# A change to a kernel

A Trainium2 kernel in raw Bass. Each change is traced through the code before it is run; then its result is given, and at the end why.

## The inputs

From the reference program:

~~~python
kernel_name = 'mk_metaformer_d1_conv_nchw512_r4_ecfa96'
~~~

The reference program's inputs, by name, type and shape:

~~~text
x: float32 [4, 128, 16, 16]
L0_conv_norm_g: float32 [128]
L0_conv_norm_b: float32 [128]
L0_conv_in_proj_w: float32 [128, 32]
L0_conv_conv_w: float32 [64, 4]
L0_conv_conv_b: float32 [64]
L0_conv_x_proj_w: float32 [34, 64]
L0_conv_dt_proj_w: float32 [64, 2]
L0_conv_dt_proj_b: float32 [64]
L0_conv_A_log: float32 [64, 16]
L0_conv_D_param: float32 [64]
L0_conv_out_proj_w: float32 [32, 64]
L0_conv_proj_w: float32 [128, 128]
L0_conv_proj_b: float32 [128]
L0_conv_skip_scale: float32 [1]
L0_ffn_router_w: float32 [16, 128]
L0_ffn_gate_w: float32 [16, 128, 256]
L0_ffn_up_w: float32 [16, 128, 256]
L0_ffn_down_w: float32 [16, 256, 128]
~~~

## The kernel

This version passes the check below.

~~~python
from contextlib import ExitStack
import numpy as np
import concourse.bass as bass
from concourse import mybir
P = 128
BATCH, C, T = 4, 128, 256
CHUNKS, DM, DI = 4, 32, 64
PAIRS = CHUNKS // 2
NS = 16
RANK = 2
TAPS = 4
E, F = 16, 256
FH = F // P
HALVES = 2
N = BATCH * T // HALVES
GROUPS = HALVES * PAIRS
DTK = 2 * RANK + 1
LN2 = float(np.log(2.0))
LOG1P = (2.00000001, 0.66666317, 0.40024839, 0.27961494, 0.28174741)
BLK = N // P
EPS_IN, EPS = 1e-6, 1e-5
WCH = 2
CHUNKS_W = 2 * E // WCH
SCAN0, SCAN1 = 0, PAIRS * NS
STEPS = GROUPS * NS
POOL0 = 3 * NS
POOL_SLOTS = 20
PIECES = 9
F32, F32R, U32 = mybir.dt.float32, mybir.dt.float32r, mybir.dt.uint32
ALU, ACT = mybir.AluOpType, mybir.ActivationFunctionType
COLS = {}
_at = 0
for _name, _width in (("norm_g", 1), ("norm_b", 1), ("proj_b", 1), ("skip", 1), ("conv_w", TAPS), ("conv_b", 1),
                      ("D", 1), ("A_log", NS), ("in_x", P), ("in_z", P), ("bc", P), ("dt_in", 2 * RANK),
                      ("dt_out", P), ("out", 2 * DM), ("proj", P), ("router", E)):
    COLS[_name] = (_at, _at + _width)
    _at += _width
NPACK = _at
def build(nc, x, params, gate_w, up_w, down_w, out):
    with ExitStack() as ctx:
        def sb(name, shape, dt=F32):
            return ctx.enter_context(nc.sbuf_tensor(name, shape, dt))
        bank = [ctx.enter_context(nc.psum_tensor(f"bank{i}", [P, N], F32)) for i in range(8)]
        DECAY = (0, 1)
        STATE_SUM = (7, 6, 7)
        BACK = ((4, 5, 6), (0, 1, 2))
        YSUM, SPREAD = 6, 7
        def b_bank(k):
            return (2, 5)[k % 2] if k < SCAN1 - 2 else 2
        def c_bank(k):
            return (3, 4)[k % 2] if k < SCAN1 - 2 else 3
        def gate_bank(k, f):
            return 0 if k >= E and f else 4
        def up_bank(k, f):
            return 1 if k >= E and f else 5
        X = sb("X", [P, HALVES, N])
        par = sb("par", [P, NPACK])
        W_hi = [sb("Wg_hi", [P, E, F], F32R), sb("Wu_hi", [P, E, F], F32R)]
        W_lo = [sb("Wg_lo", [P, E, F], F32R), sb("Wu_lo", [P, E, F], F32R)]
        Wd = sb("Wd", [P, E, FH, C])
        mean_w = sb("mean_w", [P, P])
        var_in_w = sb("var_in_w", [P, P])
        cst = sb("cst", [P, 4])
        ident = sb("ident", [P, P])
        iota_e = sb("iota_e", [P, BLK, E])
        sel = sb("sel", [P, NS, P], F32R)
        sel_e = sb("sel_e", [P // 2, E, P], F32R)
        A = sb("A", [P, NS])
        xm = sb("xm", [P, HALVES, N])
        sq = sb("sq", [P, HALVES, N])
        chk = sb("chk", [P, HALVES, N])
        xc = sb("xc", [P, GROUPS, N])
        zs = sb("zs", [P, GROUPS, N])
        dt = sb("dt", [P, GROUPS, N])
        dtx = sb("dtx", [P, GROUPS, N])
        BC = sb("BC", [P, GROUPS, N], F32R)
        y = sb("y", [P, GROUPS, N])
        ring = sb("ring", [P, 3 + 2 + 2 + 3, N])
        u, Bs, h, hc = ring[:, 0:3], ring[:, 3:5], ring[:, 5:7], ring[:, 7:10]
        L = sb("L", [P, BLK, E])
        top = sb("top", [P, BLK, 8])
        topi = sb("topi", [P, BLK, 8], U32)
        topf = sb("topf", [P, BLK, 2])
        w01 = sb("w01", [P, BLK, 2])
        e1 = sb("e1", [P, BLK, 1])
        oh = sb("oh", [P, 2, BLK, E])
        cpad = sb("cpad", [P, BLK, P // 2])
        CE = sb("CE", [P // 2, HALVES, N], F32R)
        tn_hi = sb("tn_hi", [P, HALVES, N], F32R)
        tn_lo = sb("tn_lo", [P, HALVES, N], F32R)
        xs_hi = sb("xs_hi", [P, 2, N], F32R)
        xs_lo = sb("xs_lo", [P, 2, N], F32R)
        xs = xc[:, 0, :]
        th = dt[:, 0:FH]
        hid = (y[:, 0:FH], zs[:, 0:FH])
        tn = xm
        dtr = ring[0:DTK, 5:5 + GROUPS]
        lr = ring[:, 0:GROUPS]
        lw = dtx
        sel_tmp = y[:].rearrange("p g n -> p (g n)")
        sel_e_tmp = dt[0:64].rearrange("p g n -> p (g n)")
        stage = (ring[:, 4], ring[:, 9])
        eps_in, eps, zero, mln2 = (cst[:, i:i + 1] for i in range(4))
        def p(name):
            a, b = COLS[name]
            return par[:, a:b]
        names = ("x_in0 x_in1 par_in wd_in const0 const1 ident_r sel0 sel1 sel_r sele_r A_r cen_r sq_r mean_r var_r ln_r "
                 "rstd_r norm_r chk_r xi_r z_r conv_r xc_r zs_r bc_r dtraw_r dtr_r dtp_r bch_r bcl_r abs_r lz_r lw_r "
                 "lq_r lp_r dt_r dtx_r pB pC Bs_r dA_r u_r scan_r hc_r red_r acc_r yg_r y_r op_r y2_r y3_r "
                 "pj_r x1_r tn_r tnh_r tnl_r lg_r L_r top_r topi_r topf_r dif_r ex_r sum_r w0_r w1_r eq_r ow_r ce_r "
                 "tr_r ceh_r cel_r ceb_r xs_r xsh_r xsl_r g_r up_r th_r m_r hid_r yd_r res_r out_d "
                 "w_hi w_lo").split() + [f"w_in{c}" for c in range(CHUNKS_W)]
        S = {n: ctx.enter_context(nc.semaphore(n)) for n in names}
        def acc_count(k):
            return sum(1 for i in range(POOL0, k) if i % NS)
        def beside(slot):
            steps = [i for i in range(POOL_SLOTS) if i % 5 != 4]
            if slot in steps:
                return POOL0 + steps.index(slot)
            return STEPS if slot == POOL_SLOTS else None
        def back_pieces(e):
            first = POOL_SLOTS // FH + 1
            i, room = e - first, E - first
            return range(PIECES * i // room, PIECES * (i + 1) // room) if i >= 0 else ()
        block = ctx.enter_context(nc.Block())
        @block.sync
        def _(sp):
            for hb in range(HALVES):
                sp.dma_start(X[:, hb, :].rearrange("p (b t) -> p b t", t=T),
                             x[2 * hb:2 * hb + 2].rearrange("b c t -> c b t")).then_inc(S[f"x_in{hb}"], 16)
            for c in range(CHUNKS_W):
                if c >= 2:
                    sp.wait_ge(S["w_lo"], c - 1)
                src = (gate_w, up_w)[c * WCH // E][c * WCH % E:c * WCH % E + WCH]
                sp.dma_start(stage[c % 2].rearrange("p (e f) -> p e f", f=F), src.rearrange("e h f -> h e f"))\
                    .then_inc(S[f"w_in{c}"], 16)
                if c == 3:
                    sp.dma_start(Wd[:], down_w.rearrange("e (f p) h -> p e f h", p=P)).then_inc(S["wd_in"], 16)
            for hb in range(HALVES):
                sp.wait_ge(S["res_r"], hb + 1)
                sp.dma_start(out[2 * hb:2 * hb + 2].rearrange("b c t -> c b t"),
                             X[:, hb, :].rearrange("p (b t) -> p b t", t=T)).then_inc(S["out_d"], 16)
            sp.wait_ge(S["out_d"], 16 * HALVES)
        @block.gpsimd
        def _(pool):
            g = nc.gpsimd
            g.memset(mean_w[:], 1.0 / C).then_inc(S["const0"], 1)
            g.memset(var_in_w[:], (1.0 + EPS) / C).then_inc(S["const0"], 1)
            for i, value in enumerate((EPS_IN * EPS, EPS, 0.0, -LN2)):
                g.memset(cst[:, i:i + 1], value).then_inc(S["const0"], 1)
            g.memset(sel_tmp, 0.0).then_inc(S["sel0"], 1)
            pool.wait_ge(S["sel0"], 1)
            for q in range(4):
                v = sel_tmp[32 * q:32 * q + 32, :].rearrange("r (s j d) -> r s j d", s=NS, j=2)
                g.affine_select(out=v, in_=v, compare_op=ALU.not_equal, fill=1.0, base=0,
                                pattern=[[-1, NS], [-NS, 2], [0, DI]], channel_multiplier=1).then_inc(S["sel1"], 1)
            pool.wait_ge(S["sel1"], 4)
            g.memset(dtr, 1.0).then_inc(S["const1"], 1)
            g.memset(cpad[:], 0.0).then_inc(S["const1"], 1)
            g.iota(iota_e[:], pattern=[[0, BLK], [1, E]], base=0, channel_multiplier=0,
                   allow_small_or_imprecise_dtypes=True).then_inc(S["const1"], 1)
            g.memset(ident[:], 0.0).then_inc(S["sel0"], 1)
            pool.wait_ge(S["sel0"], 2)
            g.affine_select(out=ident[:], in_=ident[:], compare_op=ALU.not_equal, fill=1.0, base=0,
                            pattern=[[-1, P]], channel_multiplier=1).then_inc(S["ident_r"], 1)
            g.memset(sel_e_tmp, 0.0).then_inc(S["sel0"], 1)
            pool.wait_ge(S["sel0"], 3)
            for part in range(2):
                v = sel_e_tmp[32 * part:32 * part + E, :].rearrange("r (e m) -> r e m", e=E)
                g.affine_select(out=v, in_=v, compare_op=ALU.not_equal, fill=0.5, base=0,
                                pattern=[[-1, E], [0, P]], channel_multiplier=1).then_inc(S["sel1"], 1)
            pool.wait_ge(S["sel1"], 6)
            def split_rest(c):
                pool.wait_ge(S["w_hi"], c + 1)
                w, es = c * WCH // E, slice(c * WCH % E, c * WCH % E + WCH)
                g.tensor_tensor(W_lo[w][:, es], stage[c % 2].rearrange("p (e f) -> p e f", f=F),
                                W_hi[w][:, es].bitcast(F32), ALU.subtract).then_inc(S["w_lo"], 1)
            for c in range(CHUNKS_W):
                split_rest(c)
            for gr in range(GROUPS):
                pool.wait_ge(S["dt_r"], gr + 1)
                g.tensor_tensor(dtx[:, gr, :], dt[:, gr, :], xc[:, gr, :], ALU.mult).then_inc(S["dtx_r"], 1)
            def scan_input(k):
                pool.wait_ge(S["Bs_r"], k + 1)
                if k >= 3:
                    pool.wait_ge(S["scan_r"], 2 * (k - 2))
                g.tensor_tensor(u[:, k % 3], dtx[:, k // NS, :], Bs[:, k % 2], ALU.mult).then_inc(S["u_r"], 1)
            def add_state(k):
                if k > POOL0:
                    pool.wait_ge(S["hc_r"], k + 1)
                    pool.wait_ge(S["acc_r"], acc_count(k))
                    g.tensor_tensor(y[:, k // NS, :], y[:, k // NS, :], hc[:, k % 3], ALU.add).then_inc(S["acc_r"], 1)
            def split_scaled(k):
                pool.wait_ge(S["xsh_r"], k + 1)
                if k >= 2:
                    pool.wait_ge(S["up_r"], FH * (k - 1))
                g.tensor_tensor(xs_lo[:, k % 2, :], xs, xs_hi[:, k % 2, :].bitcast(F32), ALU.subtract)\
                    .then_inc(S["xsl_r"], 1)
            pool.wait_ge(S["dtx_r"], GROUPS)
            for k in range(SCAN0, POOL0):
                scan_input(k)
            split_scaled(0)
            for slot in range(FH * E):
                k = beside(slot)
                if k is not None:
                    if k < STEPS:
                        scan_input(k)
                    add_state(k - 1)
                if slot % FH == 0 and slot // FH + 1 < E:
                    split_scaled(slot // FH + 1)
            for e in range(E):
                split_scaled(E + e)
        @block.scalar
        def _(act):
            a = nc.scalar
            act.dma_start(par[:], params).then_inc(S["par_in"], 16)
            a.preload_act_table_set("natural_log_exp_and_others")
            act.wait_ge(S["par_in"], 16)
            act.wait_ge(S["const0"], 6)
            a.activation(A[:], p("A_log"), ACT.Exp, bias=zero).then_inc(S["A_r"], 1)
            def square(hb, n):
                act.wait_ge(S["cen_r"], n + 1)
                a.activation(sq[:, hb, :], xm[:, hb, :], ACT.Square, bias=zero).then_inc(S["sq_r"], 1)
            def inverse_std(hb, n, b, bias):
                act.wait_ge(S["var_r"], n + 1)
                a.activation(sq[:, hb, :], bank[b][:], ACT.Ln, bias=bias).then_inc(S["ln_r"], 1)
                act.wait_ge(S["ln_r"], n + 1)
                a.activation(sq[:, hb, :], sq[:, hb, :], ACT.Exp, scale=-0.5, bias=zero).then_inc(S["rstd_r"], 1)
            def round_weights(c):
                act.wait_ge(S[f"w_in{c}"], 16)
                w, es = c * WCH // E, slice(c * WCH % E, c * WCH % E + WCH)
                a.activation(W_hi[w][:, es], stage[c % 2].rearrange("p (e f) -> p e f", f=F), ACT.Copy)\
                    .then_inc(S["w_hi"], 1)
            for hb in range(HALVES):
                square(hb, hb)
            for hb in range(HALVES):
                inverse_std(hb, hb, 2 + hb, eps_in)
            a.preload_act_table_set("silu_and_others")
            round_weights(0)
            round_weights(1)
            for gr in range(GROUPS):
                act.wait_ge(S["z_r"], gr + 1)
                a.activation(zs[:, gr, :], bank[gr][:], ACT.Silu, bias=zero).then_inc(S["zs_r"], 1)
            for gr in range(GROUPS):
                act.wait_ge(S["conv_r"], TAPS * GROUPS - GROUPS + gr + 1)
                a.activation(xc[:, gr, :], y[:, gr, :], ACT.Silu, bias=p("conv_b")).then_inc(S["xc_r"], 1)
            a.preload_act_table_set("sigmoid_and_others")
            for c in range(2, 8):
                round_weights(c)
            act.wait_ge(S["const1"], 3)
            for gr in range(GROUPS):
                act.wait_ge(S["dtraw_r"], gr + 1)
                a.activation(dtr[0:2 * RANK, gr, :], bank[gr][0:2 * RANK, :], ACT.Copy).then_inc(S["dtr_r"], 1)
                act.wait_ge(S["bc_r"], gr + 1)
                a.activation(BC[:, gr, :], bank[4 + gr][:], ACT.Copy).then_inc(S["bch_r"], 1)
            for gr in range(GROUPS):
                act.wait_ge(S["dtp_r"], gr + 1)
                act.wait_ge(S["sele_r"], 1)
                a.activation(dt[:, gr, :], bank[gr][:], ACT.Abs, bias=zero).then_inc(S["abs_r"], 1)
                act.wait_ge(S["abs_r"], gr + 1)
                a.activation(dt[:, gr, :], dt[:, gr, :], ACT.Sigmoid, scale=-1.0, bias=mln2).then_inc(S["lz_r"], 1)
                act.wait_ge(S["lz_r"], gr + 1)
                a.activation(lw[:, gr, :], dt[:, gr, :], ACT.Square, bias=zero).then_inc(S["lw_r"], 1)
            a.preload_act_table_set("natural_log_exp_and_others")
            for c in range(8, CHUNKS_W):
                round_weights(c)
            def copy_b(k):
                act.wait_ge(S["pB"], k + 1)
                if k >= 2:
                    act.wait_ge(S["u_r"], k - 1)
                a.activation(Bs[:, k % 2], bank[b_bank(k)][:], ACT.Copy).then_inc(S["Bs_r"], 1)
            def decay(k):
                if k >= 2:
                    act.wait_ge(S["scan_r"], 2 * (k - 1))
                s = k % NS
                a.activation(bank[DECAY[k % 2]][:], dt[:, k // NS, :], ACT.Exp, scale=A[:, s:s + 1], bias=zero)\
                    .then_inc(S["dA_r"], 1)
            def scan_step(k):
                decay(k)
                if k + 2 < STEPS:
                    copy_b(k + 2)
            act.wait_ge(S["A_r"], 2)
            act.wait_ge(S["dt_r"], GROUPS)
            act.wait_ge(S["w_lo"], CHUNKS_W)
            copy_b(0)
            copy_b(1)
            for k in range(SCAN0, SCAN1):
                scan_step(k)
            def back(hb, i):
                bk = BACK[hb]
                if i == 2:
                    square(hb, HALVES + 2 * hb)
                if i in (3, 6):
                    a.preload_act_table_set("natural_log_exp_and_others")
                if i == 3:
                    inverse_std(hb, HALVES + 2 * hb, bk[2], eps)
                if i == 5:
                    square(hb, HALVES + 2 * hb + 1)
                if i == 6:
                    inverse_std(hb, HALVES + 2 * hb + 1, bk[2], eps)
                    act.wait_ge(S["tn_r"], hb + 1)
                    a.activation(tn_hi[:, hb, :], tn[:, hb, :], ACT.Copy).then_inc(S["tnh_r"], 1)
                if i == 7:
                    act.wait_ge(S["dif_r"], hb + 1)
                    a.activation(e1[:], e1[:], ACT.Exp, bias=zero).then_inc(S["ex_r"], 1)
                if i == 8:
                    act.wait_ge(S["tr_r"], BLK * (hb + 1))
                    a.activation(CE[:, hb, :], bank[bk[1]][0:64, :], ACT.Copy).then_inc(S["ceh_r"], 1)
            def round_scaled(k):
                act.wait_ge(S["xs_r"], k + 1)
                if k >= 2:
                    act.wait_ge(S["up_r"], FH * (k - 1))
                a.activation(xs_hi[:, k % 2, :], xs, ACT.Copy).then_inc(S["xsh_r"], 1)
            def gate_tanh(k, f):
                act.wait_ge(S["g_r"], FH * k + f + 1)
                if k:
                    act.wait_ge(S["hid_r"], FH * (k - 1) + f + 1)
                a.activation(th[:, f, :], bank[gate_bank(k, f)][:], ACT.Tanh, scale=0.5, bias=zero).then_inc(S["th_r"], 1)
            for k in range(SCAN1, POOL0):
                scan_step(k)
                if k % 2:
                    back(0, (k - SCAN1) // 2)
            back(0, PIECES - 1)
            a.preload_act_table_set("exp_and_others")
            round_scaled(0)
            for k in range(HALVES * E):
                for f in range(FH):
                    gate_tanh(k, f)
                    j = beside(FH * k + f)
                    if j is not None and j < STEPS:
                        scan_step(j)
                    if f == 0 and k + 1 < HALVES * E and k != E - 1:
                        round_scaled(k + 1)
                if k < E:
                    for i in back_pieces(k):
                        back(1, i)
                if k == E - 1:
                    round_scaled(E)
        @block.vector
        def _(dve):
            v = nc.vector
            def centre(hb, n, b, src):
                dve.wait_ge(S["mean_r"], n + 1)
                v.tensor_tensor(xm[:, hb, :], src, bank[b][:], ALU.subtract).then_inc(S["cen_r"], 1)
            def scale(hb, n, name="norm_r"):
                dve.wait_ge(S["rstd_r"], n + 1)
                v.tensor_tensor(xm[:, hb, :], xm[:, hb, :], sq[:, hb, :], ALU.mult).then_inc(S[name], 1)
            for hb in range(HALVES):
                centre(hb, hb, hb, X[:, hb, :])
            dve.wait_ge(S["sel1"], 4)
            v.tensor_copy(sel[:].rearrange("p s m -> p (s m)"), sel_tmp).then_inc(S["sel_r"], 1)
            dve.wait_ge(S["A_r"], 1)
            v.tensor_scalar(A[:], A[:], -1.0, None, ALU.mult).then_inc(S["A_r"], 1)
            for hb in range(HALVES):
                scale(hb, hb)
            dve.wait_ge(S["par_in"], 16)
            for hb in range(HALVES):
                dve.wait_ge(S["norm_r"], hb + 1)
                v.tensor_scalar(chk[:, hb, :], xm[:, hb, :], p("norm_g"), p("norm_b"), ALU.mult, ALU.add)\
                    .then_inc(S["chk_r"], 1)
            dve.wait_ge(S["sel_r"], 1)
            cw = COLS["conv_w"][0]
            for tap in range(TAPS):
                for gr in range(GROUPS):
                    w = par[:, cw + TAPS - 1 - tap:cw + TAPS - tap]
                    src = bank[4 + gr][:].rearrange("p (b t) -> p b t", t=T)[:, :, 0:T - tap]
                    dst = y[:, gr, :].rearrange("p (b t) -> p b t", t=T)[:, :, tap:T]
                    if tap == 0:
                        dve.wait_ge(S["xi_r"], gr + 1)
                        v.tensor_scalar(dst, src, w, None, ALU.mult).then_inc(S["conv_r"], 1)
                    else:
                        dve.wait_ge(S["conv_r"], (tap - 1) * GROUPS + gr + 1)
                        v.scalar_tensor_tensor(dst, src, w, dst, ALU.mult, ALU.add).then_inc(S["conv_r"], 1)
            dve.wait_ge(S["sel1"], 6)
            v.tensor_copy(sel_e[:].rearrange("p e m -> p (e m)"), sel_e_tmp).then_inc(S["sele_r"], 1)
            for gr in range(GROUPS):
                dve.wait_ge(S["bch_r"], gr + 1)
                for r in (slice(32, 64), slice(96, 128)):
                    v.tensor_tensor(BC[r, gr, :], bank[4 + gr][r, :], BC[r, gr, :].bitcast(F32), ALU.subtract)\
                        .then_inc(S["bcl_r"], 1)
            for gr in range(GROUPS):
                dve.wait_ge(S["lw_r"], gr + 1)
                v.tensor_scalar(lr[:, gr, :], lw[:, gr, :], LOG1P[4], LOG1P[3], ALU.mult, ALU.add).then_inc(S["lq_r"], 1)
            for i in (None, 2, 1):
                for gr in range(GROUPS):
                    dve.wait_ge(S["lq_r"], (0 if i is None else 3 - i) * GROUPS + gr + 1)
                    v.scalar_tensor_tensor(lr[:, gr, :], lr[:, gr, :], 0.0 if i is None else LOG1P[i], lw[:, gr, :],
                                           ALU.add, ALU.mult).then_inc(S["lq_r"], 1)
            for gr in range(GROUPS):
                dve.wait_ge(S["lq_r"], 3 * GROUPS + gr + 1)
                v.scalar_tensor_tensor(lr[:, gr, :], lr[:, gr, :], LOG1P[0], dt[:, gr, :], ALU.add, ALU.mult)\
                    .then_inc(S["lp_r"], 1)
            for gr in range(GROUPS):
                dve.wait_ge(S["lp_r"], gr + 1)
                v.scalar_tensor_tensor(dt[:, gr, :], bank[gr][:], 0.0, lr[:, gr, :], ALU.max, ALU.add)\
                    .then_inc(S["dt_r"], 1)
            def scan(k):
                dve.wait_ge(S["dA_r"], k + 1)
                dve.wait_ge(S["u_r"], k + 1)
                if k >= 2:
                    dve.wait_ge(S["hc_r"], k - 1)
                for b in range(2):
                    t = slice(b * T, (b + 1) * T)
                    v.tensor_tensor_scan(h[:, k % 2, t], bank[DECAY[k % 2]][:, t], u[:, k % 3, t], 0.0,
                                         ALU.mult, ALU.add).then_inc(S["scan_r"], 1)
            def weigh(k):
                dve.wait_ge(S["pC"], k + 1)
                dve.wait_ge(S["scan_r"], 2 * (k + 1))
                if k >= 3:
                    dve.wait_ge(S["red_r"], min(k - 2, POOL0))
                if k - 3 > POOL0:
                    dve.wait_ge(S["acc_r"], acc_count(k - 2))
                dst = y[:, k // NS, :] if k == POOL0 else hc[:, k % 3]
                v.tensor_tensor(dst, h[:, k % 2], bank[c_bank(k)][:], ALU.mult).then_inc(S["hc_r"], 1)
            def finish_group(gr):
                if gr < GROUPS - 1:
                    dve.wait_ge(S["red_r"], NS * (gr + 1))
                    total = bank[STATE_SUM[gr]][:]
                else:
                    dve.wait_ge(S["acc_r"], acc_count(STEPS))
                    total = y[:, gr, :]
                v.scalar_tensor_tensor(y[:, gr, :], xc[:, gr, :], p("D"), total, ALU.mult, ALU.add)\
                    .then_inc(S["yg_r"], 1)
                dve.wait_ge(S["yg_r"], gr + 1)
                v.tensor_tensor(y[:, gr, :], y[:, gr, :], zs[:, gr, :], ALU.mult).then_inc(S["y_r"], 1)
            def back(hb, i):
                bk = BACK[hb]
                if i == 0:
                    finish_group(PAIRS * hb + 1)
                if i == 1:
                    dve.wait_ge(S["op_r"], hb + 1)
                    v.scalar_tensor_tensor(chk[:, hb, :], chk[:, hb, :], p("skip"), bank[bk[0]][:], ALU.mult, ALU.add)\
                        .then_inc(S["y2_r"], 1)
                if i == 2:
                    centre(hb, HALVES + 2 * hb, bk[1], chk[:, hb, :])
                if i == 3:
                    scale(hb, HALVES + 2 * hb)
                    dve.wait_ge(S["norm_r"], HALVES + hb + 1)
                    v.tensor_scalar(chk[:, hb, :], xm[:, hb, :], p("norm_g"), p("norm_b"), ALU.mult, ALU.add)\
                        .then_inc(S["y3_r"], 1)
                if i == 4:
                    dve.wait_ge(S["pj_r"], hb + 1)
                    v.scalar_tensor_tensor(X[:, hb, :], bank[bk[0]][:], p("proj_b"), X[:, hb, :], ALU.add, ALU.add)\
                        .then_inc(S["x1_r"], 1)
                if i == 5:
                    centre(hb, HALVES + 2 * hb + 1, bk[1], X[:, hb, :])
                if i == 6:
                    scale(hb, HALVES + 2 * hb + 1, "tn_r")
                    dve.wait_ge(S["tnh_r"], hb + 1)
                    v.tensor_tensor(tn_lo[:, hb, :], tn[:, hb, :], tn_hi[:, hb, :].bitcast(F32), ALU.subtract)\
                        .then_inc(S["tnl_r"], 1)
                if i == 7:
                    dve.wait_ge(S["lg_r"], hb + 1)
                    v.tensor_copy(L[:].rearrange("p b e -> p (b e)"), bank[bk[0]][:, 0:BLK * E]).then_inc(S["L_r"], 1)
                    dve.wait_ge(S["L_r"], hb + 1)
                    for b in range(BLK):
                        v.max(top[:, b, :], L[:, b, :]).then_inc(S["top_r"], 1)
                    for b in range(BLK):
                        dve.wait_ge(S["top_r"], BLK * hb + b + 1)
                        v.max_index(topi[:, b, :], top[:, b, :], L[:, b, :]).then_inc(S["topi_r"], 1)
                    v.tensor_tensor(e1[:], top[:, :, 1:2], top[:, :, 0:1], ALU.subtract).then_inc(S["dif_r"], 1)
                    dve.wait_ge(S["topi_r"], BLK * (hb + 1))
                    v.tensor_copy(topf[:], topi[:, :, 0:2]).then_inc(S["topf_r"], 1)
                if i == 8:
                    dve.wait_ge(S["topf_r"], hb + 1)
                    for j in range(2):
                        v.tensor_tensor(oh[:, j], iota_e[:], topf[:, :, j:j + 1].broadcast_to([P, BLK, E]),
                                        ALU.is_equal).then_inc(S["eq_r"], 1)
                    dve.wait_ge(S["ex_r"], hb + 1)
                    v.tensor_scalar(w01[:, :, 0:1], e1[:], 1.0, None, ALU.add).then_inc(S["sum_r"], 1)
                    dve.wait_ge(S["sum_r"], hb + 1)
                    v.reciprocal(w01[:, :, 0:1], w01[:, :, 0:1]).then_inc(S["w0_r"], 1)
                    dve.wait_ge(S["w0_r"], hb + 1)
                    v.tensor_tensor(w01[:, :, 1:2], e1[:], w01[:, :, 0:1], ALU.mult).then_inc(S["w1_r"], 1)
                    dve.wait_ge(S["w1_r"], hb + 1)
                    for j in range(2):
                        dve.wait_ge(S["eq_r"], 2 * hb + j + 1)
                        v.tensor_tensor(oh[:, j], oh[:, j], w01[:, :, j:j + 1].broadcast_to([P, BLK, E]), ALU.mult)\
                            .then_inc(S["ow_r"], 1)
                    dve.wait_ge(S["ow_r"], 2 * hb + 2)
                    for part in range(2):
                        v.tensor_tensor(cpad[:, :, 32 * part:32 * part + E], oh[:, 0], oh[:, 1], ALU.add)\
                            .then_inc(S["ce_r"], 1)
                    dve.wait_ge(S["ceh_r"], hb + 1)
                    v.tensor_tensor(CE[32:64, hb, :], bank[bk[1]][32:64, :], CE[32:64, hb, :].bitcast(F32),
                                    ALU.subtract).then_inc(S["cel_r"], 1)
            def scale_tokens(k):
                dve.wait_ge(S["ceb_r"], k + 1)
                if k:
                    dve.wait_ge(S["xsl_r"], k)
                v.tensor_tensor(xs, tn[:, k // E, :], bank[SPREAD][:], ALU.mult).then_inc(S["xs_r"], 1)
            def gate(k, f):
                dve.wait_ge(S["th_r"], FH * k + f + 1)
                v.scalar_tensor_tensor(th[:, f, :], th[:, f, :], 1.0, bank[gate_bank(k, f)][:], ALU.add, ALU.mult)\
                    .then_inc(S["m_r"], 1)
            def hidden(k, f):
                dve.wait_ge(S["up_r"], FH * k + f + 1)
                dve.wait_ge(S["m_r"], FH * k + f + 1)
                if k >= 2:
                    dve.wait_ge(S["yd_r"], FH * (k - 2) + f + 1)
                v.tensor_tensor(hid[k % 2][:, f, :], th[:, f, :], bank[up_bank(k, f)][:], ALU.mult).then_inc(S["hid_r"], 1)
            for k in range(SCAN0, SCAN1):
                scan(k)
                if k:
                    weigh(k - 1)
                if k == NS + 3:
                    finish_group(0)
            for k in range(SCAN1, POOL0):
                scan(k)
                weigh(k - 1)
                if k % 2:
                    back(0, (k - SCAN1) // 2)
            weigh(POOL0 - 1)
            back(0, PIECES - 1)
            finish_group(2)
            scale_tokens(0)
            for k in range(HALVES * E):
                for f in range(FH):
                    gate(k, f)
                    j = beside(FH * k + f)
                    if j is not None and j < STEPS:
                        scan(j)
                    hidden(k, f)
                    if j is not None and j > POOL0:
                        weigh(j - 1)
                    if f == 0 and k + 1 < HALVES * E and k != E - 1:
                        scale_tokens(k + 1)
                if k < E:
                    for i in back_pieces(k):
                        back(1, i)
                if k % E == E - 1:
                    if k == E - 1:
                        scale_tokens(E)
                    hb = k // E
                    dve.wait_ge(S["yd_r"], (k + 1) * FH)
                    v.tensor_tensor(X[:, hb, :], X[:, hb, :], bank[YSUM][:], ALU.add).then_inc(S["res_r"], 1)
        @block.tensor
        def _(pe):
            t = nc.tensor
            pe.wait_ge(S["const0"], 2)
            def mm(o, w, r, name, start=True, stop=True):
                return t.matmul(o, w, r, start=start, stop=stop).then_inc(S[name], 1)
            def mean(b, src):
                mm(bank[b][:], mean_w[:], src, "mean_r")
            def variance(hb, n, b, w):
                pe.wait_ge(S["sq_r"], n + 1)
                mm(bank[b][:], w[:], sq[:, hb, :], "var_r")
            for hb in range(HALVES):
                pe.wait_ge(S[f"x_in{hb}"], 16)
                mean(hb, X[:, hb, :])
            for hb in range(HALVES):
                variance(hb, hb, 2 + hb, var_in_w)
            pe.wait_ge(S["par_in"], 16)
            for hb in range(HALVES):
                pe.wait_ge(S["chk_r"], hb + 1)
                for q in range(PAIRS):
                    rows = slice(64 * q, 64 * q + 64)
                    mm(bank[4 + 2 * hb + q][:], p("in_x")[rows], chk[rows, hb, :], "xi_r")
            pe.wait_ge(S["cen_r"], HALVES)
            pe.wait_ge(S["ln_r"], HALVES)
            for hb in range(HALVES):
                for q in range(PAIRS):
                    rows = slice(64 * q, 64 * q + 64)
                    mm(bank[2 * hb + q][:], p("in_z")[rows], chk[rows, hb, :], "z_r")
            for gr in range(GROUPS):
                pe.wait_ge(S["xc_r"], gr + 1)
                pe.wait_ge(S["zs_r"], gr + 1)
                mm(bank[gr][0:2 * RANK, :], p("dt_in"), xc[:, gr, :], "dtraw_r")
                mm(bank[4 + gr][:], p("bc"), xc[:, gr, :], "bc_r")
            for gr in range(GROUPS):
                pe.wait_ge(S["dtr_r"], gr + 1)
                mm(bank[gr][:], p("dt_out")[0:DTK], dtr[:, gr, :], "dtp_r")
            pe.wait_ge(S["sel_r"], 1)
            pe.wait_ge(S["ident_r"], 1)
            pe.wait_ge(S["bcl_r"], 2 * GROUPS)
            pe.wait_ge(S["dt_r"], GROUPS)
            def sum_state(k):
                gr, s = divmod(k, NS)
                if k == 2 * NS:
                    pe.wait_ge(S["yg_r"], 2)
                elif s == 0 and gr:
                    pe.wait_ge(S["hc_r"], k)
                pe.wait_ge(S["hc_r"], k + 1)
                mm(bank[STATE_SUM[gr]][:], ident[:], hc[:, k % 3], "red_r", s == 0, s == NS - 1)
            def spread_b(k):
                used = k if b_bank(k) == b_bank(k - 1) else k - 1
                if used > 0:
                    pe.wait_ge(S["Bs_r"], used)
                mm(bank[b_bank(k)][:], sel[0:64, k % NS, :], BC[0:64, k // NS, :], "pB")
            def spread_c(k):
                used = k if c_bank(k) == c_bank(k - 1) else k - 1
                if used > 0:
                    pe.wait_ge(S["hc_r"], used)
                mm(bank[c_bank(k)][:], sel[64:128, k % NS, :], BC[64:128, k // NS, :], "pC")
            spread_b(0)
            spread_c(0)
            spread_b(1)
            for k in range(SCAN0, SCAN1):
                spread_b(k + 2)
                if k + 1 < SCAN1 - 2:
                    spread_c(k + 1)
                if k >= 2:
                    sum_state(k - 2)
                if k >= SCAN1 - 2:
                    spread_c(k)
            def back(hb, i):
                bk = BACK[hb]
                if i == 1:
                    for q in range(PAIRS):
                        pe.wait_ge(S["y_r"], 2 * hb + q + 1)
                        o = t.matmul(bank[bk[0]][64 * q:64 * q + 64, :], p("out"), y[:, 2 * hb + q, :],
                                     start=True, stop=True)
                    o.then_inc(S["op_r"], 1)
                if i == 2:
                    pe.wait_ge(S["y2_r"], hb + 1)
                    mean(bk[1], chk[:, hb, :])
                if i == 3:
                    variance(hb, HALVES + 2 * hb, bk[2], mean_w)
                if i == 4:
                    pe.wait_ge(S["y3_r"], hb + 1)
                    mm(bank[bk[0]][:], p("proj"), chk[:, hb, :], "pj_r")
                if i == 5:
                    pe.wait_ge(S["x1_r"], hb + 1)
                    mean(bk[1], X[:, hb, :])
                if i == 6:
                    variance(hb, HALVES + 2 * hb + 1, bk[2], mean_w)
                if i == 7:
                    pe.wait_ge(S["tn_r"], hb + 1)
                    for b in range(BLK):
                        o = t.matmul(bank[bk[0]][:, b * E:(b + 1) * E], tn[:, hb, b * P:(b + 1) * P], p("router"),
                                     start=True, stop=True)
                    o.then_inc(S["lg_r"], 1)
                if i == 8:
                    pe.wait_ge(S["ce_r"], 2 * (hb + 1))
                    for b in range(BLK):
                        t.transpose(bank[bk[1]][0:64, b * P:(b + 1) * P], cpad[:, b, :], ident[:])\
                            .then_inc(S["tr_r"], 1)
            def spread_gate(k):
                pe.wait_ge(S["cel_r"], k // E + 1)
                if k:
                    pe.wait_ge(S["xs_r"], k)
                mm(bank[SPREAD][:], sel_e[:, k % E, :], CE[:, k // E, :], "ceb_r")
            def product(b, w, k, f, hi, lo, name):
                ws = slice(f * P, (f + 1) * P)
                t.matmul(bank[b][:], W_hi[w][:, k % E, ws], hi, start=True, stop=False)
                t.matmul(bank[b][:], W_hi[w][:, k % E, ws], lo, start=False, stop=False)
                mm(bank[b][:], W_lo[w][:, k % E, ws], hi, name, False, True)
            def down(k, f):
                pe.wait_ge(S["hid_r"], FH * k + f + 1)
                e = k % E
                if e == 0 and f == 0 and k:
                    pe.wait_ge(S["res_r"], k // E)
                mm(bank[YSUM][:], Wd[:, e, f, :], hid[k % 2][:, f, :], "yd_r",
                   e == 0 and f == 0, e == E - 1 and f == FH - 1)
            for k in range(SCAN1, POOL0):
                spread_b(k + 2)
                sum_state(k - 2)
                spread_c(k)
                if k % 2:
                    back(0, (k - SCAN1) // 2)
            sum_state(POOL0 - 2)
            sum_state(POOL0 - 1)
            back(0, PIECES - 1)
            pe.wait_ge(S["sele_r"], 1)
            pe.wait_ge(S["wd_in"], 16)
            pe.wait_ge(S["w_lo"], CHUNKS_W)
            pe.wait_ge(S["yg_r"], 3)
            spread_gate(0)
            for k in range(HALVES * E):
                hb = k // E
                if k == E:
                    pe.wait_ge(S["cel_r"], HALVES)
                for f in range(FH):
                    slot = FH * k + f
                    if f == 0:
                        pe.wait_ge(S["tnl_r"], hb + 1)
                    if slot:
                        pe.wait_ge(S["m_r"], slot if gate_bank(k, f) == gate_bank((slot - 1) // FH, 1 - f) else slot - 1)
                    product(gate_bank(k, f), 0, k, f, tn_hi[:, hb, :], tn_lo[:, hb, :], "g_r")
                    j = beside(slot)
                    if j is not None:
                        if j + 2 < STEPS:
                            spread_b(j + 2)
                        if j > POOL0:
                            spread_c(j - 1)
                    if f == 0:
                        pe.wait_ge(S["xsl_r"], k + 1)
                    if slot:
                        pe.wait_ge(S["hid_r"], slot if up_bank(k, f) == up_bank((slot - 1) // FH, 1 - f) else slot - 1)
                    product(up_bank(k, f), 1, k, f, xs_hi[:, k % 2, :], xs_lo[:, k % 2, :], "up_r")
                    if f == 0 and k + 1 < HALVES * E and k != E - 1:
                        spread_gate(k + 1)
                    if k % E:
                        down(k - 1, f)
                if k < E:
                    for i in back_pieces(k):
                        back(1, i)
                if k % E == E - 1:
                    if k == E - 1:
                        spread_gate(E)
                    for f in range(FH):
                        down(k, f)
def kernel(**inputs):
    import concourse.bacc as bacc
    from concourse.bass_utils import run_bass_kernel_spmd as run
    a = {k.removeprefix("L0_"): np.asarray(v) for k, v in inputs.items()}
    par = np.zeros((P, NPACK), np.float32)
    def put(name, m, row=0, col=0):
        c0 = COLS[name][0] + col
        par[row:row + m.shape[0], c0:c0 + m.shape[1]] = m
    put("norm_g", a["conv_norm_g"][:, None])
    put("norm_b", a["conv_norm_b"][:, None])
    put("proj_b", a["conv_proj_b"][:, None])
    put("skip", np.broadcast_to(a["conv_skip_scale"][:, None], (P, 1)))
    put("proj", a["conv_proj_w"].T)
    put("router", a["ffn_router_w"].T)
    for j in range(2):
        for name, key in (("conv_b", "conv_conv_b"), ("D", "conv_D_param")):
            put(name, a[key][:, None], DI * j)
        put("conv_w", a["conv_conv_w"], DI * j)
        put("A_log", a["conv_A_log"], DI * j)
        put("dt_in", a["conv_x_proj_w"].T[:, 0:RANK], DI * j, RANK * j)
        put("dt_out", a["conv_dt_proj_w"].T, RANK * j, DI * j)
        put("dt_out", a["conv_dt_proj_b"][None, :], 2 * RANK, DI * j)
        put("out", a["conv_out_proj_w"].T, DI * j, DM * j)
        for part in range(2):
            for i in range(2):
                put("bc", a["conv_x_proj_w"].T[:, RANK + NS * i:RANK + NS * (i + 1)], DI * j, 64 * i + 32 * part + NS * j)
    for q in range(CHUNKS):
        put("in_x", a["conv_in_proj_w"].T[:, 0:DI], DM * q, DI * (q % 2))
        put("in_z", a["conv_in_proj_w"].T[:, DI:2 * DI], DM * q, DI * (q % 2))
    arrays = {"x": np.ascontiguousarray(a["x"].reshape(BATCH, C, T)), "params": par, "gate_w": a["ffn_gate_w"],
              "up_w": a["ffn_up_w"], "down_w": a["ffn_down_w"]}
    nc = bacc.Bacc("TRN2", target_bir_lowering=False, num_devices=1)
    args = [nc.dram_tensor(k, v.shape, F32, kind="ExternalInput").ap() for k, v in arrays.items()]
    out = nc.dram_tensor("out", (BATCH, C, T), F32, kind="ExternalOutput").ap()
    build(nc, *args, out)
    r = run(nc, [arrays], core_ids=[0])
    return r.results[0]["out"].reshape(BATCH, C, 16, 16)
~~~

## The check

Each version is built for the chip and then run in the instruction-level simulator with its race detector on. The run must end, and the outputs must be finite and agree with the reference within bounds. A version can fail by a data race, a semaphore race, a deadlock, NaN or inf, wrong values, a read of memory that it has not written, or a refusal by the build. The simulator fills memory that was never written with NaN and refuses most reads of bytes that still belong to an earlier tile.

## Change 1, to the kernel above

~~~diff
--- before.py
+++ after.py
@@ -25,6 +25,7 @@
 STEPS = GROUPS * NS
 POOL0 = 3 * NS
 POOL_SLOTS = 20
+FRONT_W = 8
 PIECES = 9
 F32, F32R, U32 = mybir.dt.float32, mybir.dt.float32r, mybir.dt.uint32
 ALU, ACT = mybir.AluOpType, mybir.ActivationFunctionType
@@ -45,10 +46,11 @@
         STATE_SUM = (7, 6, 7)
         BACK = ((4, 5, 6), (0, 1, 2))
         YSUM, SPREAD = 6, 7
-        def b_bank(k):
-            return (2, 5)[k % 2] if k < SCAN1 - 2 else 2
+        B_BANK = 2
         def c_bank(k):
-            return (3, 4)[k % 2] if k < SCAN1 - 2 else 3
+            return 3 + k % 3 if k < SCAN1 else 3
+        def c_before(k):
+            return max((j + 1 for j in range(k) if c_bank(j) == c_bank(k)), default=0)
         def gate_bank(k, f):
             return 0 if k >= E and f else 4
         def up_bank(k, f):
@@ -99,7 +101,7 @@
         lw = dtx
         sel_tmp = y[:].rearrange("p g n -> p (g n)")
         sel_e_tmp = dt[0:64].rearrange("p g n -> p (g n)")
-        stage = (ring[:, 4], ring[:, 9])
+        stage = (sq[:, 0], sq[:, 1])
         eps_in, eps, zero, mln2 = (cst[:, i:i + 1] for i in range(4))
         def p(name):
             a, b = COLS[name]
@@ -131,6 +133,8 @@
             for c in range(CHUNKS_W):
                 if c >= 2:
                     sp.wait_ge(S["w_lo"], c - 1)
+                else:
+                    sp.wait_ge(S["norm_r"], c + 1)
                 src = (gate_w, up_w)[c * WCH // E][c * WCH % E:c * WCH % E + WCH]
                 sp.dma_start(stage[c % 2].rearrange("p (e f) -> p e f", f=F), src.rearrange("e h f -> h e f"))\
                     .then_inc(S[f"w_in{c}"], 16)
@@ -175,7 +179,7 @@
                 w, es = c * WCH // E, slice(c * WCH % E, c * WCH % E + WCH)
                 g.tensor_tensor(W_lo[w][:, es], stage[c % 2].rearrange("p (e f) -> p e f", f=F),
                                 W_hi[w][:, es].bitcast(F32), ALU.subtract).then_inc(S["w_lo"], 1)
-            for c in range(CHUNKS_W):
+            for c in range(FRONT_W):
                 split_rest(c)
             for gr in range(GROUPS):
                 pool.wait_ge(S["dt_r"], gr + 1)
@@ -199,6 +203,8 @@
             pool.wait_ge(S["dtx_r"], GROUPS)
             for k in range(SCAN0, POOL0):
                 scan_input(k)
+                if k >= 4 and k % 2 == 0 and FRONT_W + k // 2 - 2 < CHUNKS_W:
+                    split_rest(FRONT_W + k // 2 - 2)
             split_scaled(0)
             for slot in range(FH * E):
                 k = beside(slot)
@@ -236,8 +242,6 @@
             for hb in range(HALVES):
                 inverse_std(hb, hb, 2 + hb, eps_in)
             a.preload_act_table_set("silu_and_others")
-            round_weights(0)
-            round_weights(1)
             for gr in range(GROUPS):
                 act.wait_ge(S["z_r"], gr + 1)
                 a.activation(zs[:, gr, :], bank[gr][:], ACT.Silu, bias=zero).then_inc(S["zs_r"], 1)
@@ -245,8 +249,6 @@
                 act.wait_ge(S["conv_r"], TAPS * GROUPS - GROUPS + gr + 1)
                 a.activation(xc[:, gr, :], y[:, gr, :], ACT.Silu, bias=p("conv_b")).then_inc(S["xc_r"], 1)
             a.preload_act_table_set("sigmoid_and_others")
-            for c in range(2, 8):
-                round_weights(c)
             act.wait_ge(S["const1"], 3)
             for gr in range(GROUPS):
                 act.wait_ge(S["dtraw_r"], gr + 1)
@@ -254,6 +256,8 @@
                 act.wait_ge(S["bc_r"], gr + 1)
                 a.activation(BC[:, gr, :], bank[4 + gr][:], ACT.Copy).then_inc(S["bch_r"], 1)
             for gr in range(GROUPS):
+                for c in range(gr * FRONT_W // GROUPS, (gr + 1) * FRONT_W // GROUPS):
+                    round_weights(c)
                 act.wait_ge(S["dtp_r"], gr + 1)
                 act.wait_ge(S["sele_r"], 1)
                 a.activation(dt[:, gr, :], bank[gr][:], ACT.Abs, bias=zero).then_inc(S["abs_r"], 1)
@@ -262,13 +266,11 @@
                 act.wait_ge(S["lz_r"], gr + 1)
                 a.activation(lw[:, gr, :], dt[:, gr, :], ACT.Square, bias=zero).then_inc(S["lw_r"], 1)
             a.preload_act_table_set("natural_log_exp_and_others")
-            for c in range(8, CHUNKS_W):
-                round_weights(c)
             def copy_b(k):
                 act.wait_ge(S["pB"], k + 1)
                 if k >= 2:
                     act.wait_ge(S["u_r"], k - 1)
-                a.activation(Bs[:, k % 2], bank[b_bank(k)][:], ACT.Copy).then_inc(S["Bs_r"], 1)
+                a.activation(Bs[:, k % 2], bank[B_BANK][:], ACT.Copy).then_inc(S["Bs_r"], 1)
             def decay(k):
                 if k >= 2:
                     act.wait_ge(S["scan_r"], 2 * (k - 1))
@@ -276,16 +278,20 @@
                 a.activation(bank[DECAY[k % 2]][:], dt[:, k // NS, :], ACT.Exp, scale=A[:, s:s + 1], bias=zero)\
                     .then_inc(S["dA_r"], 1)
             def scan_step(k):
-                decay(k)
+                if k + 3 < STEPS:
+                    copy_b(k + 3)
                 if k + 2 < STEPS:
-                    copy_b(k + 2)
+                    decay(k + 2)
             act.wait_ge(S["A_r"], 2)
             act.wait_ge(S["dt_r"], GROUPS)
-            act.wait_ge(S["w_lo"], CHUNKS_W)
-            copy_b(0)
-            copy_b(1)
+            for k in range(3):
+                copy_b(k)
+            for k in range(2):
+                decay(k)
             for k in range(SCAN0, SCAN1):
                 scan_step(k)
+                if k % 2 and FRONT_W + k // 2 < CHUNKS_W:
+                    round_weights(FRONT_W + k // 2)
             def back(hb, i):
                 bk = BACK[hb]
                 if i == 2:
@@ -583,26 +589,23 @@
                 pe.wait_ge(S["hc_r"], k + 1)
                 mm(bank[STATE_SUM[gr]][:], ident[:], hc[:, k % 3], "red_r", s == 0, s == NS - 1)
             def spread_b(k):
-                used = k if b_bank(k) == b_bank(k - 1) else k - 1
-                if used > 0:
-                    pe.wait_ge(S["Bs_r"], used)
-                mm(bank[b_bank(k)][:], sel[0:64, k % NS, :], BC[0:64, k // NS, :], "pB")
+                if k:
+                    pe.wait_ge(S["Bs_r"], k)
+                mm(bank[B_BANK][:], sel[0:64, k % NS, :], BC[0:64, k // NS, :], "pB")
             def spread_c(k):
-                used = k if c_bank(k) == c_bank(k - 1) else k - 1
-                if used > 0:
-                    pe.wait_ge(S["hc_r"], used)
+                if c_before(k):
+                    pe.wait_ge(S["hc_r"], c_before(k))
                 mm(bank[c_bank(k)][:], sel[64:128, k % NS, :], BC[64:128, k // NS, :], "pC")
-            spread_b(0)
-            spread_c(0)
-            spread_b(1)
+            for k in range(3):
+                spread_b(k)
+            for k in range(2):
+                spread_c(k)
             for k in range(SCAN0, SCAN1):
-                spread_b(k + 2)
-                if k + 1 < SCAN1 - 2:
-                    spread_c(k + 1)
+                spread_b(k + 3)
+                if k + 2 < SCAN1:
+                    spread_c(k + 2)
                 if k >= 2:
                     sum_state(k - 2)
-                if k >= SCAN1 - 2:
-                    spread_c(k)
             def back(hb, i):
                 bk = BACK[hb]
                 if i == 1:
@@ -653,7 +656,7 @@
                 mm(bank[YSUM][:], Wd[:, e, f, :], hid[k % 2][:, f, :], "yd_r",
                    e == 0 and f == 0, e == E - 1 and f == FH - 1)
             for k in range(SCAN1, POOL0):
-                spread_b(k + 2)
+                spread_b(k + 3)
                 sum_state(k - 2)
                 spread_c(k)
                 if k % 2:
@@ -679,8 +682,8 @@
                     product(gate_bank(k, f), 0, k, f, tn_hi[:, hb, :], tn_lo[:, hb, :], "g_r")
                     j = beside(slot)
                     if j is not None:
-                        if j + 2 < STEPS:
-                            spread_b(j + 2)
+                        if j + 3 < STEPS:
+                            spread_b(j + 3)
                         if j > POOL0:
                             spread_c(j - 1)
                     if f == 0:
~~~

### Trace

1. The hunks, in order.
 - `FRONT_W = 8` is a new constant.
 - `b_bank` becomes `B_BANK = 2`. `c_bank` rotates over 3, 4, 5 below SCAN1 and is 3 afterwards. `c_before` is new.
 - `stage` moves from ring slots 4 and 9 to `sq[:, 0]` and `sq[:, 1]`.
 - SP: chunks 0 and 1 now wait on `norm_r`.
 - Pool: splits 0..7 come up front. Splits 8..15 are placed inside the `scan_input` loop.
 - ACT: roundings 0..7 move into the dt loop, and 8..15 into the scan loop. The wait `S["w_lo"], CHUNKS_W` goes.
 - ACT: `scan_step(k)` becomes `copy_b(k + 3)` then `decay(k + 2)`, with a prologue of three copies and two decays.
 - PE: `spread_b` runs three ahead. `spread_c` runs two ahead in the first loop. The later loops use `k + 3` and `j + 3`.

2. Constants: STEPS = 64, SCAN1 = 32, POOL0 = 48, CHUNKS_W = 16. Each stage slot needs WCH*F = 512 floats, and `sq[:, hb, :]` holds N = 512, so the sizes match.

3. Does a weight DMA overwrite `sq` while the front normalisation uses it? Chunk c waits `norm_r >= c + 1`, which `scale(c, c)` on VectorE raises after reading `sq[:, c, :]`. That scale itself waited on `rstd_r`, so the Exp write is done. Chunks from 2 wait `w_lo >= c - 1`, the split that last read the slot, and that split waited on `w_hi`. Both readers precede the overwrite.

4. Does the later `square(0, 2)` on ACT overwrite `sq[:, 0]` while a split still reads it? It occurs at k = 37 (i = 2). The last splits, 14 and 15, follow `scan_input(16)` and `scan_input(18)`. ACT has by then passed `copy_b(40)` with `u_r >= 39`, raised by a Pool instruction queued far behind them. The Trainium skill gives the GpSimd queue as strict FIFO, per Q7 core, and completion needs all eight cores, so the reads have finished. The removed `w_lo` wait is covered there. PE keeps its own `S["w_lo"], CHUNKS_W` before the products.

5. Can the interleaved weights deadlock? ACT rounds chunk 8+m at k = 2m+1. Its DMA needs `w_lo >= 7+m`, which is split 6+m, after `scan_input(2m)` for m >= 2. Pool split 8+m, after `scan_input(4+2m)`, needs `w_hi >= 9+m`, from ACT at k = 2m+1. ACT reaching k = 2m+1 needs `copy_b(2m+4)` and so `u_r >= 2m+3`, that is `scan_input(2m+2)`. That lies behind split 6+m, whose `w_hi` came at k = 2m-3. First trip m = 0: split 7 is up front. Last trip m = 7: rounding 15 at k = 15 and split 15 after `scan_input(18)`. No cycle arises here.

6. First-loop banks. PE prologue: `spread_b(0..2)`, each waiting `Bs_r >= k`, so bank 2 has been copied out. `spread_c(0)` and `spread_c(1)` write banks 3 and 4. At k = 0: `spread_b(3)` waits `Bs_r >= 3`, met by ACT's three prologue copies, and `copy_b(2)` needs `u_r >= 1`, from `scan_input(0)` after `Bs_r >= 1`. `spread_c(2)` has `c_before` 0 and writes bank 5, whose earlier reader counted in `bcl_r`, which PE waited for. At k = 10: `spread_c(12)` in bank 3 waits `hc_r >= 10`, the weigh of step 9. Ordered.

7. Decay two ahead: `decay(k + 2)` waits `scan_r >= 2*(k + 1)`, so scan(k), the last reader of that bank, is complete. scan(k) needs `dA_r >= k + 1`, raised by ACT two steps earlier. Prologue decays 0 and 1 write banks 0 and 1 after `dt_r >= 4`. These are ordered and live.

8. The SCAN1 boundary: `spread_c(31)` is issued at k = 29 into bank 4. Then k = 32 issues `spread_c(32)` into bank 3, with `c_before` = 31 from j = 30. `back(0, 1)` writes bank 4 at k = 35 after `y_r >= 2`. `finish_group(1)` waited `red_r >= 32`, implying `hc_r >= 32`, so weigh(31) has read bank 4. Bank 5 was last used by step 29, also earlier.

9. Does `copy_b(k + 3)` stay within what Pool can supply at the end of ACT's second loop? ACT runs `for k in range(SCAN1, POOL0): scan_step(k)`, so the last is k = 47. It calls `copy_b(50)`, as 50 < 64. Inside: `act.wait_ge(S["pB"], 51)`, then `act.wait_ge(S["u_r"], k - 1)`, with k - 1 = 49.
 - `pB` 51: PE's `spread_b(50)` at k = 47 waits `Bs_r >= 50`, met by `copy_b(49)` in `scan_step(46)`. That copy needs `u_r >= 48`.
 - `u_r` is raised only by `scan_input`. Pool's loop `for k in range(SCAN0, POOL0)` runs inputs 0..47, giving 48.

10. Where does the 49th `u_r` come from? It is `scan_input(48)`, called from the slot loop with `beside(0)` = POOL0 + 0 = 48. Ahead of that loop on Pool stands `split_scaled(0)`, whose first line is `pool.wait_ge(S["xsh_r"], 1)`.

11. `xsh_r` 1 is raised only by ACT's `round_scaled(0)`, which follows the whole second loop, `back(0, PIECES - 1)` and a table preload. ACT is stopped inside `scan_step(47)`, before all of these. So ACT waits for Pool's `scan_input(48)`, and Pool waits for ACT's `round_scaled(0)`. Both streams are in program order, so no timing opens the cycle.

12. Does the old count explain why this stood before? The former `scan_step(47)` called `copy_b(49)` with `u_r >= 48`, exactly what inputs 0..47 provide. The extra step of lookahead takes the wait to 49.

13. Could other engines release it? VectorE runs scan(47) and weigh(46) and then `back(0, 7)`. At `back(0, 8)` it waits `ex_r`, an ACT instruction following `scan_step(47)`. PE stops at the `ce_r` wait in `back(0, 8)`. Neither raises `u_r` or `xsh_r`.

14. Weighing: steps 3 to 8 leave no earlier race, stale bank or unwritten read. The cycle at step 47 is certain on every schedule and precedes any output. The forecast is a deadlock, with ACT held on `u_r` 49 and Pool on `xsh_r` 1.

Verdict before the run: it deadlocks (chance of passing: 2 in 100).

### Result

The version deadlocked.

~~~text
DeadlockException: Deadlock detected!
simulate(): machine quiescent with 24 timeline(s) still parked — deadlock:
  core 0 I-1846: parked on SemWait { wait: SyncWait { sync_type: semaphore, id: 163, ant_name: Some("ex_r"), wait_mode: sem_ge_imm, wait_value: Some(1), wait_reg: None }, receive_overhead_ns: 7 }
  core 0 I-2921: parked on SemWait { wait: SyncWait { sync_type: semaphore, id: 169, ant_name: Some("ce_r"), wait_mode: sem_ge_imm, wait_value: Some(2), wait_reg: None }, receive_overhead_ns: 29 }
  core 0 I-315: parked on SemWait { wait: SyncWait { sync_type: semaphore, id: 175, ant_name: Some("xsh_r"), wait_mode: sem_ge_imm, wait_value: Some(1), wait_reg: None }, receive_overhead_ns: 35 }
  core 0 I-880: parked on SemWait { wait: SyncWait { sync_type: semaphore, id: 142, ant_name: Some("u_r"), wait_mode: sem_ge_imm, wait_value: Some(49), wait_reg: None }, receive_overhead_ns: 8 }
[cut]
~~~

## Trying a fix

Steps 9 to 11 found it: I-880 is `copy_b(50)` needing `u_r` 49, I-315 is `split_scaled(0)` needing `xsh_r` 1. `ex_r` 1 and `ce_r` 2 follow. The slots repeat it: `copy_b(51)` needs `scan_input(49)`, behind `split_scaled(1)`. Pool must lead by one.

~~~diff
--- before.py
+++ after.py
@@ -202,5 +202,5 @@
                     .then_inc(S["xsl_r"], 1)
             pool.wait_ge(S["dtx_r"], GROUPS)
-            for k in range(SCAN0, POOL0):
+            for k in range(SCAN0, POOL0 + 1):
                 scan_input(k)
                 if k >= 4 and k % 2 == 0 and FRONT_W + k // 2 - 2 < CHUNKS_W:
@@ -210,6 +210,6 @@
                 k = beside(slot)
                 if k is not None:
-                    if k < STEPS:
-                        scan_input(k)
+                    if k + 1 < STEPS:
+                        scan_input(k + 1)
                     add_state(k - 1)
                 if slot % FH == 0 and slot // FH + 1 < E:
~~~

Pool now issues input 48 before `split_scaled(0)`, and input j + 1 beside step j, so `copy_b(j + 3)` finds its `u_r` of j + 2. Each input 0 to 63 still occurs once. The three `u` slots hold, since input j + 1 waits only for scan j - 2, and its `Bs_r` comes from step j - 2. The remaining risk is a race in the moved weight staging that the deadlock hid; a pass is likely. Chance of passing: 88 in 100.

The patched version passed the check.

The clean run confirms that the deadlock is gone and that no race or wrong value lay behind it in the simulator; the patched version was not run on a chip. It cures the fault and keeps the whole change. It gives up a little freedom: `split_scaled(0)` now queues behind `scan_input(48)`. Holding ACT's `copy_b` at two ahead from step 47 on would be another place (not run), at the price of that lookahead.

## Why change 1 failed

Each stream here runs in program order, so a wait for a partner's increment never ends when that increment stands behind a wait of the partner that only a later instruction of the waiting stream can meet. The rule comes from the code. Before the change, the 48 inputs of Pool's front loop exactly met ACT's last front-loop wait. A chip would hang too (not run): the Trainium skill, in Debugging Trainium Hangs, names unsatisfiable semaphore waits as a cause.

The trace in hindsight. The forecast of a deadlock was right, and by the right cause. Steps 9 to 11 decided it, and step 13 also matches the two remaining parked waits.

Step 8 is false in "`back(0, 1)` writes bank 4 at k = 35 after `y_r >= 2`". The matmul for q = 0 writes rows 0 to 63 after `y_r` >= 1, raised by `finish_group(0)`; only q = 1 waits for 2. The bank is still safe, because PE has already passed `spread_c(35)`, which waits `hc_r` >= 35, so weigh(31) is done. The patched version's clean run agrees with the trace on `sq` and the rotated banks in the simulator.

To carry over. When one engine's lookahead is lengthened by a step, recount, at each loop's last trip and in the loop after it, how many increments the partner engine issues before its next wait for work that the first engine has still ahead of it.
